# A change to a kernel

A Trainium2 kernel in raw Bass. Each change is traced through the code before it is run; then its result is given, and at the end why.

## The inputs

From the reference program:

~~~python
kernel_name = 'mk_hybrid_d1_jaxref_r4_2c368b'
~~~

The reference program's inputs, by name, type and shape:

~~~text
L0_attn_a_x: float32 [1, 2048, 512]
L0_attn_a_Wq: float32 [512, 512]
L0_attn_a_Wk: float32 [512, 512]
L0_attn_a_Wv: float32 [512, 512]
L0_attn_a_Wo: float32 [512, 512]
L0_attn_b_Wq: float32 [512, 2048]
L0_attn_b_Wk: float32 [512, 2048]
L0_attn_b_Wv: float32 [512, 2048]
L0_attn_b_conv_q_w: float32 [2048, 4]
L0_attn_b_conv_q_b: float32 [2048]
L0_attn_b_conv_k_w: float32 [2048, 4]
L0_attn_b_conv_k_b: float32 [2048]
L0_attn_b_conv_v_w: float32 [2048, 4]
L0_attn_b_conv_v_b: float32 [2048]
L0_attn_b_Wfa: float32 [512, 128]
L0_attn_b_Wfb: float32 [128, 2048]
L0_attn_b_A_log: float32 [16]
L0_attn_b_dt_bias: float32 [2048]
L0_attn_b_Wb: float32 [512, 16]
L0_attn_b_Wga: float32 [512, 128]
L0_attn_b_Wgb: float32 [128, 2048]
L0_attn_b_o_norm_w: float32 [128]
L0_attn_b_Wo: float32 [2048, 512]
L0_ffn_Wg: float32 [512, 8]
L0_ffn_bg: float32 [8]
L0_ffn_Wgate: float32 [6, 512, 256]
L0_ffn_bgate: float32 [6, 256]
L0_ffn_Wup: float32 [6, 512, 256]
L0_ffn_bup: float32 [6, 256]
L0_ffn_Wdown: float32 [6, 256, 512]
L0_ffn_bdown: float32 [6, 512]
L0_ffn_Ws_up: float32 [512, 512]
L0_ffn_bs_up: float32 [512]
L0_ffn_Ws_down: float32 [512, 512]
L0_ffn_bs_down: float32 [512]
~~~

## The kernel

This version passes the check below. Parts that the changes do not touch are left out, as marked.

~~~python
from contextlib import ExitStack, contextmanager
import concourse.bass as bass
from concourse import mybir
F32 = mybir.dt.float32
I32 = mybir.dt.int32
ALU = mybir.AluOpType
ACT = mybir.ActivationFunctionType
AX = mybir.AxisListType
P = 128
T = 2048
D = 512
NT = T // P
KC = D // P
EPS = 1e-5
NR = 6
NE = 8
FH = 256
HC = FH // P
SC = D // P
FT = 512
FN = T // FT
# ... lines 22 to 40 left out
K_ID, K_ONE, K_JM, K_MASK, K_EPS5, K_EPS6, K_JLT = 0, 128, 256, 260, 452, 453, 454
K_N = 518
def constants():
    import numpy as np
    c = np.zeros((P, K_N), np.float32)
    p = np.arange(P)
    c[:, K_ID:K_ID + P] = np.eye(P)
    c[:, K_ONE:K_ONE + P] = 1.0
# ... lines 49 to 60 left out
    for i in range(NE):
        for j in range(i):
            c[:, K_JLT + i * NE + j] = 1.0
    return c
class Order:
    def __init__(self, eng, sem, base=0):
        self.eng, self.sem, self.base, self.n = eng, sem, base, 0
    def done(self, ins):
        ins.then_inc(self.sem, 1)
        self.n += 1
        return self.n
    def wait(self, n=None):
        self.eng.wait_ge(self.sem, self.base + (self.n if n is None else n))
@contextmanager
def stage_semaphores(nc):
    used = []
    def sem(name):
        used.append(nc.alloc_semaphore(name=name))
        return used[-1]
    yield sem
    nc.clear_and_free_semaphores(used)
    nc.all_engine_barrier()
def norm_stage(nc, tag, x_sb, xnt, ps, cst, gram=False, source=None, constants_from=None, ahead=None, store_to=None):
    with ExitStack() as c2:
        sem = c2.enter_context(stage_semaphores(nc))
        sb = lambda n, s: c2.enter_context(nc.sbuf_tensor(tag + n, s, F32))
        st = sb("stats", [P, NT, 6])
        mv = sb("meanvar", [P, NT, 2])
        rstd = sb("rstd", [P, NT])
        shift = sb("shift", [P, NT])
        xn = sb("xn", [P, 2, D])
        order = sem(tag + "dve_order")
        var_ready = sem(tag + "var_ready")
        std_ready = sem(tag + "std_ready")
        xn_ready = [sem(tag + f"xn_ready{b}") for b in range(2)]
        xn_read = [sem(tag + f"xn_read{b}") for b in range(2)]
        bank_free = [sem(tag + f"bank_free{b}") for b in range(2)]
        x_in = [sem(tag + f"x_in{q}") for q in range(4)]
        const_in = sem(tag + "const_in")
        stored = sem(tag + "stored")
        with nc.Block() as block:
            @block.sync
            def _(sp):
                if constants_from is not None:
                    sp.dma_start(cst[:, :], constants_from).then_inc(const_in, 16)
                if source is not None:
                    for q in range(4):
                        sp.dma_start(x_sb[:, 4 * q:4 * q + 4, :],
                                     source.rearrange("(n p) d -> p n d", p=P)[:, 4 * q:4 * q + 4, :]).then_inc(x_in[q], 16)
                if ahead is not None:
                    ahead(sp)
                if store_to is not None:
                    for i in range(TN):
                        for b in range(2):
                            sp.wait_ge(bank_free[b], i + 1)
                        sp.dma_start(store_to[i], xnt[:, :, i * TT:(i + 1) * TT]).then_inc(stored, 16)
                    sp.dma_start(store_to[TN], xnt[:, :, 0:TT]).then_inc(stored, 16)
                    sp.wait_ge(stored, 16 * (TN + 1))
            @block.vector
            def _(dve):
                o = Order(dve, order)
                for i in range(NT):
                    if source is not None and i % 4 == 0:
                        dve.wait_ge(x_in[i // 4], 16)
                    o.done(dve.bn_stats(st[:, i, :], x_sb[:, i, :]))
                o.wait()
                for i in range(NT):
# ... lines 128 to 132 left out
                o.done(dve.scalar_tensor_tensor(shift[:, :], mv[:, :, 0], -1.0, rstd[:, :], ALU.mult, ALU.mult))
                o.wait()
                for b in range(2):
                    dve.tensor_scalar(xn[:, b, :], x_sb[:, b, :], rstd[:, b:b + 1], shift[:, b:b + 1],
                                      ALU.mult, ALU.add).then_inc(xn_ready[b], 1)
                with dve.Fori(1, NT // 2, 1) as ii:
                    for b in range(2):
                        i = ii * 2 + b
                        dve.wait_ge(xn_read[b], ii)
                        dve.tensor_scalar(xn[:, b, :], x_sb[:, i, :], rstd[:, bass.ds(i, 1)], shift[:, bass.ds(i, 1)],
                                          ALU.mult, ALU.add).then_inc(xn_ready[b], 1)
            @block.scalar
            def _(act):
# ... lines 146 to 148 left out
                act.activation(rstd[:, :], mv[:, :, 1], ACT.Sqrt, bias=cst[:, K_EPS5:K_EPS5 + 1]).then_inc(std_ready, 1)
                with act.Fori(0, NT // 2, 1) as ii:
                    for b in range(2):
                        i = ii * 2 + b
                        act.wait_ge(xn_read[b], ii + 1)
                        act.activation(xnt[:, :, bass.ds(i * P, P)],
                                       ps[:, b, :].rearrange("p (k t) -> p k t", k=KC), ACT.Copy).then_inc(bank_free[b], 1)
            @block.tensor
            def _(pe):
                def tile(ii, first):
                    for b in range(2):
# ... lines 160 to 166 left out
                        for k in range(KC):
                            last = pe.transpose(ps[:, b, k * P:(k + 1) * P], xn[:, b, k * P:(k + 1) * P],
                                                cst[:, K_ID:K_ID + P])
# ... lines 170 to 173 left out
                with pe.Fori(1, NT // 2, 1) as ii:
                    tile(ii, False)
def attention_stage(nc, x_sb, xnt, ps, cst, dram, ahead):
    with ExitStack() as c2:
        sem = c2.enter_context(stage_semaphores(nc))
        sb = lambda n, s: c2.enter_context(nc.sbuf_tensor("at_" + n, s, F32))
# ... lines 180 to 182 left out
        w_in = {n: sem("at_in_" + n) for n in w}
        g_ready, t1_ps, t1_ready, s_ps, neg_max, exp_ready, p_ready, r1_ps, r1_ready, m_ps, m_ready, order = (
            sem("at_" + n) for n in ("g_ready", "t1_ps", "t1_ready", "s_ps", "neg_max", "exp_ready", "p_ready",
                                     "r1_ps", "r1_ready", "m_ps", "m_ready", "order"))
        y_ps = [sem(f"at_y_ps{b}") for b in range(4)]
        y_read = [sem(f"at_y_read{b}") for b in range(4)]
        with nc.Block() as block:
            @block.sync
            def _(sp):
                for n in ("wk", "wq", "wo", "wvt"):
                    sp.dma_start(w[n][:, :, :], dram[n].rearrange("(k p) n -> p k n", p=P)).then_inc(w_in[n], 16)
                ahead(sp)
            @block.tensor
            def _(pe):
                def product(banks, lhs, rhs, signal):
                    for e in range(KC):
                        for k in range(KC):
                            last = pe.matmul(ps[:, banks + e, :], lhs[:, k, e * P:(e + 1) * P], rhs[:, k, :],
                                             start=(k == 0), stop=(k == KC - 1))
                        last.then_inc(signal, 1)
                pe.wait_ge(w_in["wk"], 16)
                pe.wait_ge(g_ready, KC)
                product(0, g, w["wk"], t1_ps)
                pe.wait_ge(w_in["wq"], 16)
                pe.wait_ge(t1_ready, KC)
                product(4, w["wq"], t1, s_ps)
                pe.wait_ge(w_in["wo"], 16)
                pe.wait_ge(p_ready, KC)
                product(0, pr, w["wo"], r1_ps)
                pe.wait_ge(w_in["wvt"], 16)
# ... lines 213 to 215 left out
                for i in range(NT):
# ... lines 217 to 219 left out
                    for k in range(KC):
                        last = pe.matmul(ps[:, b, :], xnt[:, k, i * P:(i + 1) * P], m[:, k, :],
# ... lines 222 to 224 left out
            def _(act):
                for e in range(KC):
                    act.activation(g[:, e, :], ps[:, 4 + e, :], ACT.Copy).then_inc(g_ready, 1)
                for e in range(KC):
                    act.wait_ge(t1_ps, e + 1)
                    act.activation(t1[:, e, :], ps[:, e, :], ACT.Copy).then_inc(t1_ready, 1)
                for e in range(KC):
                    act.wait_ge(neg_max, e + 1)
                    act.activation(pr[:, e, :], ps[:, 4 + e, :], ACT.Exp, bias=nmx[:, e:e + 1], scale=0.25,
                                   accum_out=rs[:, e:e + 1]).then_inc(exp_ready, 1)
                for e in range(KC):
                    act.wait_ge(r1_ps, e + 1)
                    act.activation(r1[:, e, :], ps[:, e, :], ACT.Copy).then_inc(r1_ready, 1)
                for e in range(KC):
                    act.wait_ge(m_ps, e + 1)
                    act.activation(m[:, e, :], ps[:, 4 + e, :], ACT.Copy).then_inc(m_ready, 1)
            @block.vector
            def _(dve):
                o = Order(dve, order)
                for e in range(KC):
                    dve.wait_ge(s_ps, e + 1)
                    o.done(dve.reduce_max(mx[:, e:e + 1], ps[:, 4 + e, :], AX.X))
                    o.wait()
                    dve.tensor_scalar(nmx[:, e:e + 1], mx[:, e:e + 1], -0.25, None, ALU.mult).then_inc(neg_max, 1)
                for e in range(KC):
                    dve.wait_ge(exp_ready, e + 1)
                    o.done(dve.reciprocal(rc[:, e:e + 1], rs[:, e:e + 1]))
                    o.wait()
                    dve.tensor_scalar(pr[:, e, :], pr[:, e, :], rc[:, e:e + 1], None, ALU.mult).then_inc(p_ready, 1)
                for i in range(NT):
                    b = i % 4
                    dve.wait_ge(y_ps[b], i // 4 + 1)
                    dve.tensor_tensor(x_sb[:, i, :], ps[:, b, :], x_sb[:, i, :], ALU.add).then_inc(y_read[b], 1)
def ffn_stage(nc, tag, x_sb, xnt, ps, cst, dram, store_to, wg, wu, wgu_in):
    with ExitStack() as c2:
        sem = c2.enter_context(stage_semaphores(nc))
        sb = lambda n, s: c2.enter_context(nc.sbuf_tensor(tag + n, s, F32))
        wd = sb("wdown", [P, NR, HC, D])
        wsu = sb("wsup", [P, KC, D])
        wsd = sb("wsdown", [P, SC, D])
        wr = sb("wrouter", [P, KC, NE])
        br = sb("brouter", [P, NE])
        bg = sb("bgate", [P, NR * HC])
# ... lines 268 to 405 stand in the diff
                col = lg[:, :, :].unsqueeze(2).broadcast_to([P, NT, NE, NE])
# ... lines 407 to 450 stand in the diff
        sb = lambda n, s: c2.enter_context(nc.sbuf_tensor("dl_" + n, s, F32))
        xt = sb("xt", [P, KC, TT])
        state = sb("state", [P, H, P])
        wab = sb("wab", [P, KC, 2 * P + H])
        wfb = sb("wfb", [P, H * P])
        wgb = sb("wgb", [P, H * P])
        wqkv = sb("wqkv", [P, 2, 3, KC, P])
        par = sb("par", [P, H, 17])
        nega = sb("nega", [P, H])
        onw = sb("onw", [P, 1])
        kq = sb("kq", [P, 2, NG, HJ, C])
        kk = sb("kk", [P, NG, HJ, C])
        dec = sb("dec", [P, NG, HJ, C])
        val = sb("val", [P, NG, P])
        amat = sb("amat", [P, NG, 2, C])
        bdt = sb("bdt", [P, NG, HJ, C])
        bda = sb("bda", [P, NG, HJ, C])
        halo = sb("halo", [P, H, 3, 3])
        tot = sb("tot", [P, NG, HJ])
        kap = sb("kap", [P, 2 * NG])
        nkap = sb("nkap", [P, NG])
        oss = sb("oss", [P, NG])
        ofac = sb("ofac", [P, NG])
        fg = sb("fg", [P, 2, TT])
        beta = sb("beta", [H, TT])
        kapt = sb("kapt", [GH, 2, P])
        kb = sb("kb", [P, C])
        bb = sb("bb", [P, C])
        rbuf = sb("rbuf", [P, 2, P])
        ubuf = sb("ubuf", [P, 2, P])
        junk = sb("junk", [P, 2, P])
        waited = sb("waited", [P, HG + 3 * LEVELS1])
        ubd = sb("ubd", [P, HJ, P])
        tmp = sb("tmp", [P, 7188])
# ... lines 485 to 504 left out
        a_dram = nc.dram_tensor("akk_blocks", [HG, NC_, HJ, C, C], F32).ap()
        t_dram = nc.dram_tensor("t_blocks", [HG, NC_, HJ, C, C], F32).ap()
        k_dram = nc.dram_tensor("inverse_norms", [NG, P], F32).ap()
        b_dram = nc.dram_tensor("betas", [HG, NC_, HJ, C], F32).ap()
        ident = cst[:, K_ID:K_ID + P]
        names = """wab_in par_in wfb_in wgb_in const_ready xt_in fg_ps fg_ready beta_ps beta_ready beta_out beta_in halo_in halo_out proj_ps
# ... lines 511 to 513 left out
            o_scaled gate_ps gate_ready ot_ps ot_ready y_ps y_ready x_loaded x_stored unit_in dve_order act_order
            pool_order""".split()
        s = {n: sem("dl_" + n) for n in names}
        pair = lambda n: [sem(f"dl_{n}{b}") for b in range(2)]
        w_in, wo_in = pair("w_in"), pair("wo_in")
        kapt_out, kapt_in, a_out, a_in = pair("kapt_out"), pair("kapt_in"), pair("a_out"), pair("a_in")
        t_out, t_in = pair("t_out"), pair("t_in")
        with nc.Block() as block:
            @block.sync
            def _(sp):
# ... lines 524 to 528 left out
                for h in range(2):
                    sp.dma_start(wqkv[:, h], d["dw_qkv"][h]).then_inc(w_in[h], 16)
                    sp.dma_start(*((wfb[:], d["dwfb"]), (wgb[:], d["dwgb"]))[h]).then_inc((s["wfb_in"], s["wgb_in"])[h], 16)
                with sp.Fori(0, TN, 1) as i:
# ... lines 533 to 549 left out
                    for h in range(2, H):
                        sp.wait_ge(s["proj_ps"], i * H + (h - 1))
                        sp.dma_start(wqkv[:, h % 2], d["dw_qkv"][h]).then_inc(w_in[h % 2], 16)
# ... lines 553 to 561 left out
                    for h in range(2):
                        sp.wait_ge(s["proj_ps"], i * H + (H - 1 + h))
                        sp.dma_start(wqkv[:, h], d["dw_qkv"][h]).then_inc(w_in[h], 16)
# ... lines 565 to 581 left out
                    for n in range(2):
                        sp.dma_start(xio[:, n, :], x_in[bass.ds(i * TT + n * P, P), :]).then_inc(s["x_loaded"], 16)
# ... lines 584 to 587 left out
                    for n in range(2):
                        sp.dma_start(x_out[bass.ds(i * TT + n * P, P), :], xio[:, n, :]).then_inc(s["x_stored"], 16)
                sp.wait_ge(s["x_stored"], TN * 32 + 16)
                sp.wait_ge(s["xt_in"], (TN + 1) * 16)
                for h in range(2):
                    sp.wait_ge(w_in[h], (TN * (H // 2) + 1) * 16)
            @block.gpsimd
            def _(pool):
# ... lines 596 to 600 left out
                with pool.Fori(0, TN, 1) as i:
                    pool.wait_ge(s["y_ready"], i * 2 + 1)
                    o = Order(pool, s["pool_order"], i * POOL_PER_STEP)
                    ones = cst[:, K_ONE:K_ONE + 1].unsqueeze(2).broadcast_to([P, 3, 3])
                    def halo_in(h):
# ... lines 606 to 608 left out
                        pool.tensor_tensor(raw[h % 2][:, :, 0:3], halo[:, h], ones, ALU.mult).then_inc(s["halo_in"], 1)
                    def square(h):
# ... lines 611 to 615 left out
                        pool.tensor_tensor(sq[:, 0, :, j, :], k_, k_, ALU.mult)
                        pool.tensor_tensor(sq[:, 1, :, j, :], q_, q_, ALU.mult).then_inc(s["squared"], 1)
                    halo_in(0)
                    for h in range(H):
# ... lines 620 to 624 left out
                        pool.tensor_tensor(halo[:, h], tail, ones, ALU.mult).then_inc(s["halo_out"], 1)
# ... lines 626 to 629 left out
                    for hf in range(2):
# ... lines 631 to 638 left out
                        for j in range(HJ):
                            q = slice(C * j, C * j + C)
                            last = pool.tensor_tensor(bda[q, gs, j, :], amat[q, gs, 1, :],
                                                      kap[q, gs].unsqueeze(2).broadcast_to([C, GH, C]), ALU.mult)
# ... lines 643 to 649 left out
                        o.done(pool.tensor_tensor(z, z, b_.unsqueeze(2).broadcast_to(block_), ALU.mult))
                        o.wait()
                        o.done(pool.tensor_tensor(b_, k_, b_, ALU.mult))
                        pool.wait_ge(a_in[hf], (i + 1) * 16)
                        o.wait()
                        o.done(pool.tensor_tensor(n_, n_, k_.unsqueeze(2).broadcast_to(block_), ALU.mult))
                        o.wait()
                        o.done(pool.tensor_tensor(n_, n_, b_.unsqueeze(1).broadcast_to(block_), ALU.mult))
                        for r in range(C - 1):
                            part = [64, r + 1, C - 1 - r]
                            o.wait()
                            o.done(pool.tensor_tensor(zt_[:, 0:r + 1, r + 1:C], z[:, 0:r + 1, r:r + 1].broadcast_to(part),
                                                      n_[:, r:r + 1, r + 1:C].broadcast_to(part), ALU.mult))
                            o.wait()
                            ins = pool.tensor_tensor(z[:, 0:r + 1, r + 1:C], z[:, 0:r + 1, r + 1:C],
                                                     zt_[:, 0:r + 1, r + 1:C], ALU.subtract)
# ... lines 666 to 671 left out
            def _(act):
                act.wait_ge(s["par_in"], 16)
                act.activation(nega[:, :], par[:, :, 16], ACT.Exp).then_inc(s["act_order"], 1)
                act.wait_ge(s["act_order"], 1)
                act.activation(nega[:, :], nega[:, :], ACT.Copy, scale=-1.0).then_inc(s["act_order"], 1)
                act.wait_ge(s["act_order"], 2)
                with act.Fori(0, TN, 1) as i:
# ... lines 679 to 681 left out
                    act.activation(fg[:, :, :], ps[:, 4, :].rearrange("p (a t) -> p a t", a=2),
                                   ACT.Copy).then_inc(s["fg_ready"], 1)
                    act.wait_ge(s["beta_ps"], i + 1)
                    act.activation(beta[:, :], ps[0:H, 7, 0:TT], ACT.Sigmoid).then_inc(s["beta_ready"], 1)
                    def silu(h):
# ... lines 687 to 690 left out
                        act.activation(by_head(kq[:, 1], h), chunks(cv[h % 2][:, 0]), ACT.Silu)
                        act.activation(by_head(kk, h), chunks(cv[h % 2][:, 1]), ACT.Silu)
                        act.activation(vt[:, :, j, :], chunks(cv[h % 2][:, 2]), ACT.Silu).then_inc(s["silu_done"], 1)
                    def v_rows(hg):
                        act.wait_ge(s["v_ps"], i * HG + (hg + 1))
                        for n in range(2):
                            g0 = hg * NC_ + n * 4
                            last = act.activation(val[:, g0:g0 + 4, :], ps[:, 4 + n, :].rearrange("p (c v) -> p c v", c=4),
                                                  ACT.Copy)
                        last.then_inc(s["v_rows"], 1)
                    def softplus(hg):
# ... lines 702 to 708 left out
                        lo.done(act.activation(sp_w, sp_w, ACT.Exp, scale=-1.0))
                        lo.wait()
                        lo.done(act.activation(sp_ln, sp_w, ACT.Ln, bias=cst[:, K_ONE:K_ONE + 1]))
                    def decay(hg):
                        act.wait_ge(s["sp_sum"], i * HG + (hg + 1))
                        for h in range(HJ * hg, HJ * hg + HJ):
                            last = act.activation(by_head(dec, h), by_head(dec, h), ACT.Exp, scale=nega[:, h:h + 1])
                        last.then_inc(s["decay_ready"], 1)
                    def roots(hf):
                        act.wait_ge(s["sums_ps"], i * HG + 2 * (hf + 1))
                        act.activation(kap_half(hf), sums[:, :, GH * hf:GH * hf + GH], ACT.Sqrt,
                                       bias=cst[:, K_EPS6:K_EPS6 + 1]).then_inc(s["roots_ready"], 1)
                    def norms_by_group(hf):
                        act.wait_ge(s["kapt_ps"], i * 2 + (hf + 1))
                        act.activation(kapt[:, hf, :], ps[0:GH, 6, P:2 * P], ACT.Copy).then_inc(s["kapt_ready"], 1)
                    def late_keys(hf):
                        act.wait_ge(s["tot_ready"], i * 2 + (hf + 1))
                        act.wait_ge(s["kap_ready"], i * 2 + (hf + 1))
                        for n in range(4):
                            act.wait_ge(s["kkt_ps"], i * 8 + (4 * hf + n + 1))
                            for m in range(4):
                                g = GH * hf + 4 * n + m
                                last = act.activation(kkt[:, g, :], ps[:, KKT_BANK[hf][n], m * P:(m + 1) * P], ACT.Copy,
                                                      scale=kap[:, g:g + 1])
                            last.then_inc(s["kkt_read"], 1)
                    def gate(hg, u):
# ... lines 735 to 737 left out
                        act.activation(sg[hg % 2][:, 2 * u:2 * u + 2, :], ps[:, 4, :].rearrange("p (h t) -> p h t", h=2),
                                       ACT.Sigmoid).then_inc(s["gate_ready"], 1)
                    def recurrence(hf):
                        for m in range(GH + 1):
                            n = GH * hf + m
                            if m < GH:
# ... lines 744 to 750 left out
                                act.activation(ubuf[:, m % 2, :], ps[:, 1, 0:P], ACT.Copy).then_inc(s["u_ready"], 1)
# ... lines 752 to 761 left out
                    def o_root(hf):
                        act.wait_ge(s["ofac_var"], i * 2 + (hf + 1))
                        f = ofac[:, GH * hf:GH * hf + GH]
                        act.activation(f, f, ACT.Sqrt, bias=cst[:, K_EPS5:K_EPS5 + 1]).then_inc(s["ofac_std"], 1)
                    for h in range(H):
# ... lines 767 to 774 left out
                        for a in range(3):
                            act.activation(cv[b][:, a], ps[:, 2 * b + a // 2, (a % 2) * TT:(a % 2 + 1) * TT], ACT.Identity,
                                           bias=par[:, h, 12 + a:13 + a], scale=par[:, h, 4 * a + 3:4 * a + 4])
                        act.activation(by_head(dec, h), chunks(ps[:, 2 * b + 1, TT:2 * TT]), ACT.Identity,
                                       bias=par[:, h, 15:16]).then_inc(s["proj_read"], 1)
# ... lines 780 to 811 left out
            def _(dve):
                dve.wait_ge(s["const_ready"], 1)
                dve.memset(state[:], 0.0).then_inc(s["y_ready"], 1)
                def carry(col):
                    dve.tensor_tensor(waited[:, col:col + 1], cst[:, K_ONE:K_ONE + 1], cst[:, K_ONE:K_ONE + 1], ALU.mult)
                with dve.Fori(0, TN, 1) as i:
# ... lines 818 to 840 left out
                    def softplus(hg):
# ... lines 842 to 848 left out
                        dve.scalar_tensor_tensor(by_group(dec, hg), by_group(dec, hg), 0.0, sp_ln,
                                                 ALU.max, ALU.add).then_inc(s["sp_sum"], 1)
                    def level(lv, g0, g1, bank, ready, done, last_done, col):
# ... lines 852 to 854 left out
                        if lv == 0:
# ... lines 856 to 860 left out
                            dve.tensor_tensor(kq[:, 1, gs], kq[:, 1, gs], dec[:, gs], ALU.mult).then_inc(done, 1)
# ... lines 862 to 879 left out
                        dve.tensor_tensor(left, left, right, ALU.mult).then_inc(done, 1)
# ... lines 881 to 887 left out
                    def inverse_norms(hf):
# ... lines 889 to 892 left out
                        dve.tensor_scalar(nkap[:, gs], kap[:, gs], -1.0, None, ALU.mult).then_inc(s["kap_ready"], 1)
# ... lines 894 to 896 left out
                    def o_factor(hf):
# ... lines 898 to 902 left out
                        dve.scalar_tensor_tensor(f, f, 1.0 / (P * P), kapq, ALU.mult, ALU.mult).then_inc(s["ofac_var"], 1)
                    def o_scale(hf):
# ... lines 905 to 911 left out
                        for hg in (2 * hf, 2 * hf + 1):
                            gs = slice(hg * NC_, (hg + 1) * NC_)
                            dve.tensor_tensor(val[:, gs, :], val[:, gs, :],
                                              ofac[:, gs].unsqueeze(2).broadcast_to([P, NC_, P]),
                                              ALU.mult).then_inc(s["o_scaled"], 1)
                    def turned(hg, cc):
                        dve.wait_ge(s["ot_ps"], i * 8 + (2 * hg + cc + 1))
                        dve.wait_ge(s["gate_ready"], i * 8 + (2 * hg + 2))
                        dve.scalar_tensor_tensor(
                            ot[:, HJ * hg:HJ * hg + HJ, cc * P:cc * P + P],
                            ps[:, turn_bank(hg, cc), :].rearrange("p (j t) -> p j t", j=HJ), onw[:, 0:1],
                            sg[hg % 2][:, :, cc * P:cc * P + P], ALU.mult, ALU.mult).then_inc(s["ot_ready"], 1)
                    def recurrence(hf):
                        decayed = {}
                        for m in range(GH + 2):
                            n = GH * hf + m
                            if m < GH:
# ... lines 929 to 932 left out
                                dve.scalar_tensor_tensor(rbuf[:, m % 2, :], ps[:, 0, 0:P], nkap[:, g:g + 1], val[:, g, :],
                                                         ALU.mult, ALU.add).then_inc(s["r_ready"], 1)
                            if 1 <= m <= GH:
# ... lines 936 to 938 left out
                                dve.tensor_tensor(st, st, ps[:, 3, :].rearrange("p (h v) -> p h v", h=HJ),
                                                  ALU.add).then_inc(s["s_read"], 1)
                            if m < GH:
# ... lines 942 to 945 left out
                                decayed[m] = o.done(dve.tensor_tensor(
                                    st, st, tot[:, step_group(n), :].unsqueeze(2).broadcast_to([P, HJ, P]), ALU.mult))
# ... lines 948 to 985 left out
                    for n in range(2):
                        dve.tensor_tensor(xio[:, n, :], ps[:, 6 + n, :], xio[:, n, :], ALU.add).then_inc(s["y_ready"], 1)
                    assert o.n == DVE_PER_STEP, o.n
            @block.tensor
            def _(pe):
                pe.wait_ge(s["wab_in"], 16)
                with pe.Fori(0, TN, 1) as i:
# ... lines 993 to 1003 left out
                    def project(h):
                        b = h % 2
                        pe.wait_ge(w_in[b], (i * (H // 2) + (h // 2 + 1)) * 16)
# ... lines 1007 to 1017 left out
                    def group(hg):
# ... lines 1019 to 1030 left out
                        for w in range(2):
                            for c in range(NC_):
                                col = w * NG + hg * NC_ + c
                                last = pe.matmul(ps[:, 6, col:col + 1], sq[:, w, c].rearrange("p j t -> p (j t)"),
                                                 cst[:, K_ONE:K_ONE + 1], start=True, stop=True)
# ... lines 1036 to 1071 left out
                    def gate(hg, u):
# ... lines 1073 to 1076 left out
                        if 2 * hg + u > 0:
                            pe.wait_ge(s["gate_ready"], i * 8 + (2 * hg + u))
# ... lines 1079 to 1083 left out
                    def turn(hg, cc):
                        t = 2 * hg + cc
                        pe.wait_ge(s["o_scaled"], i * HG + (hg + 1))
                        pe.wait_ge(s["gate_ready"], i * 8 + (4 if hg < 2 else 8))
# ... lines 1088 to 1171 left out
                    pe.wait_ge(s["gate_ready"], i * 8 + 4)
# ... lines 1173 to 1190 left out
def program(nc, d, out, until=9):
    with ExitStack() as ctx:
        sem = lambda n: ctx.enter_context(nc.semaphore(n))
        ps = ctx.enter_context(nc.psum_tensor("psum", [P, 8, 512], F32))
        cst = ctx.enter_context(nc.sbuf_tensor("constants_sb", [P, K_N], F32))
        x1 = nc.dram_tensor("x_after_attention", [T, D], F32).ap()
        x2 = nc.dram_tensor("x_after_experts", [T, D], F32).ap()
        x3 = nc.dram_tensor("x_after_delta", [T, D], F32).ap()
        xnt_dram = nc.dram_tensor("xn_transposed", [TN + 1, P, KC, TT], F32).ap()
        def gates_weights(c2, n):
            wg = c2.enter_context(nc.sbuf_tensor(f"wgate{n}", [P, NR, KC, FH], F32))
            wu = c2.enter_context(nc.sbuf_tensor(f"wup{n}", [P, NR, KC, FH], F32))
            wgu_in = sem(f"wgu_in{n}")
            def ahead(sp):
                sp.dma_start(wg[:], d["wgate"]).then_inc(wgu_in, 16)
                sp.dma_start(wu[:], d["wup"]).then_inc(wgu_in, 16)
            return wg, wu, wgu_in, ahead
        with ExitStack() as c2:
            x_sb = c2.enter_context(nc.sbuf_tensor("x1_sb", [P, NT, D], F32))
            xnt = c2.enter_context(nc.sbuf_tensor("xnt1_sb", [P, KC, T], F32))
            wg, wu, wgu_in, ahead = gates_weights(c2, 1)
            norm_stage(nc, "n1_", x_sb, xnt, ps, cst, gram=True, source=d["x"], constants_from=d["constants"])
            attention_stage(nc, x_sb, xnt, ps, cst, d, ahead)
            norm_stage(nc, "n2_", x_sb, xnt, ps, cst)
            ffn_stage(nc, "f1_", x_sb, xnt, ps, cst, d, x2 if until > 1 else out, wg, wu, wgu_in)
            if until == 1:
                return
            norm_stage(nc, "n3_", x_sb, xnt, ps, cst, store_to=xnt_dram)
        delta_stage(nc, x2, x3 if until > 2 else out, xnt_dram, ps, cst, d)
        if until == 2:
            return
        with ExitStack() as c2:
            x_sb = c2.enter_context(nc.sbuf_tensor("x3_sb", [P, NT, D], F32))
            xnt = c2.enter_context(nc.sbuf_tensor("xnt3_sb", [P, KC, T], F32))
            wg, wu, wgu_in, ahead = gates_weights(c2, 2)
            norm_stage(nc, "n4_", x_sb, xnt, ps, cst, source=x3, ahead=ahead)
            ffn_stage(nc, "f2_", x_sb, xnt, ps, cst, d, out, wg, wu, wgu_in)
def arrange(inputs):
    import numpy as np
# ... lines 1230 to 1236 stand in the diff
    d["router"] = rows(f["ffn_Wg"], KC)
    d["brouter"] = np.broadcast_to(f["ffn_bg"], (P, NE))
    d["wgate"] = f["ffn_Wgate"].reshape(NR, KC, P, FH).transpose(2, 0, 1, 3)
    d["wup"] = f["ffn_Wup"].reshape(NR, KC, P, FH).transpose(2, 0, 1, 3)
    d["wdown"] = f["ffn_Wdown"].reshape(NR, HC, P, D).transpose(2, 0, 1, 3)
    d["wsup"], d["wsdown"] = rows(f["ffn_Ws_up"], KC), rows(f["ffn_Ws_down"], SC)
    d["bgate"] = f["ffn_bgate"].reshape(NR * HC, P).T
    d["bup"] = f["ffn_bup"].reshape(NR * HC, P).T
    d["bsup"] = f["ffn_bs_up"].reshape(SC, P).T
    d["bdown"] = np.concatenate([f["ffn_bdown"], f["ffn_bs_down"][None]])
    heads = lambda a: a.reshape(KC, P, H, P).transpose(2, 1, 0, 3)
    d["dw_qkv"] = np.stack([heads(f["attn_b_Wq"]), heads(f["attn_b_Wk"]), heads(f["attn_b_Wv"])], 2)
    per = [f[f"attn_b_conv_{n}_w"].reshape(H, P, 4).transpose(1, 0, 2) for n in "qkv"]
    per += [f[f"attn_b_conv_{n}_b"].reshape(H, P, 1).transpose(1, 0, 2) for n in "qkv"]
    per += [f["attn_b_dt_bias"].reshape(H, P, 1).transpose(1, 0, 2)]
    per += [np.broadcast_to(f["attn_b_A_log"][None, :, None], (P, H, 1))]
    d["dheads"] = np.concatenate(per, 2)
    d["dwa"] = np.concatenate([rows(f["attn_b_Wfa"], KC), rows(f["attn_b_Wga"], KC), rows(f["attn_b_Wb"], KC)], 2)
    d["dwfb"], d["dwgb"] = f["attn_b_Wfb"], f["attn_b_Wgb"]
    d["donorm"] = f["attn_b_o_norm_w"].reshape(P, 1)
    d["dwo"] = f["attn_b_Wo"].reshape(H // 2, 2, P, D).transpose(0, 2, 1, 3)
    return {k: np.ascontiguousarray(v) for k, v in d.items()}
def kernel(**inputs):
    import numpy as np
    import concourse.bacc as bacc
    from concourse.bass_utils import run_bass_kernel_spmd
    arrays = arrange(inputs)
    nc = bacc.Bacc("TRN2", target_bir_lowering=False, num_devices=1)
    d = {n: nc.dram_tensor("in_" + n, a.shape, mybir.dt.from_np(a.dtype), kind="ExternalInput").ap()
         for n, a in arrays.items()}
    out = nc.dram_tensor("out", (T, D), F32, kind="ExternalOutput").ap()
    program(nc, d, out)
    r = run_bass_kernel_spmd(nc, [{"in_" + n: a for n, a in arrays.items()}], core_ids=[0])
    return r.results[0]["out"].reshape(1, T, D)
~~~

## The check

Each version is built for the chip and then run in the instruction-level simulator with its race detector on. The run must end, and the outputs must be finite and agree with the reference within bounds. A version can fail by a data race, a semaphore race, a deadlock, NaN or inf, wrong values, a read of memory that it has not written, or a refusal by the build. The simulator fills memory that was never written with NaN and refuses most reads of bytes that still belong to an earlier tile.

## Change 1, to the kernel above

~~~diff
--- before.py
+++ after.py
@@ -268,138 +268,146 @@
         bu = sb("bup", [P, NR * HC])
         bs = sb("bshared", [P, SC])
         bd = sb("bdown", [NR + 1, D])
-        sel = sb("select", [NE, NR, P])
         wt = sb("weights_t", [NE, T])
-        wts = sb("weights_t_step", [NE, FT])
-        wb = sb("weights_b", [P, NR, FT])
+        wb = sb("weights_b", [P, 2, NR, FT])
         act_g = sb("act_g", [P, 2, FT])
         hid = sb("hidden", [P, 2, FT])
         lg = sb("logits", [P, NT, NE])
         pw = sb("probs", [P, NT, NE])
         mxl = sb("max", [P, NT])
         sm = sb("sum", [P, NT])
-        cmp_a = act_g[:, :, :].rearrange("p a (b c d) -> p (a b) c d", c=NE, d=NE)
-        cmp_b = hid[:, :, :].rearrange("p a (b c d) -> p (a b) c d", c=NE, d=NE)
-        names = ("w_in", "wr_in", "wd_in", "wsh_in", "order", "logits_ps", "logits_max", "exp_ready", "probs_ready", "wt_ps",
-                 "wt_ready", "acc_ps", "acc_read", "stored", "wts_ready", "bcast_ps", "bcast_ready", "step_read")
-        (w_in, wr_in, wd_in, wsh_in, order, logits_ps, logits_max, exp_ready, probs_ready, wt_ps, wt_ready, acc_ps,
-         acc_read, stored, wts_ready, bcast_ps, bcast_ready, step_read) = (sem(tag + n) for n in names)
+        rank = sb("rank", [P, NT, NE])
+        wtp = sb("weights_by_tile", [P, P])
+        cmp_a, cmp_b = (wb[:, 0, 2 * n:2 * n + 2, :].rearrange("p a (b c d) -> p (a b) c d", c=NE, d=NE) for n in range(2))
+        names = ("w_in", "wr_in", "wd_in", "wsu_in", "wsd_in", "wb_in", "wt_out", "order", "logits_ps", "logits_max",
+                 "exp_ready", "probs_ready", "wt_ps", "wt_ready", "acc_ps", "acc_read", "stored", "gated")
+        (w_in, wr_in, wd_in, wsu_in, wsd_in, wb_in, wt_out, order, logits_ps, logits_max, exp_ready, probs_ready, wt_ps,
+         wt_ready, acc_ps, acc_read, stored, gated) = (sem(tag + n) for n in names)
         up_ps, gate_ready, hid_ready, hid_read = ([sem(tag + f"{n}{b}") for b in range(2)]
                                                   for n in ("up_ps", "gate_ready", "hid_ready", "hid_read"))
-        units = [(n, c) for n in range(NR) for c in range(HC)] + [(NR, c) for c in range(SC)]
+        units = [(NR, c) for c in range(SC)] + [(n, c) for n in range(NR) for c in range(HC)]
         NU = len(units)
-        per_slot = NU // 2
+        ALL = FN * NU
+        routed = lambda v: NR * HC * (v // NU) + max(v % NU - SC, 0)
+        wt_dram = nc.dram_tensor(tag + "weights_by_expert", [NT, NE, P], F32).ap()
         x_dram = store_to.rearrange("(n p) d -> n p d", p=P)
         with nc.Block() as block:
             @block.sync
             def _(sp):
                 sp.dma_start(wr[:, :, :], dram["router"]).then_inc(wr_in, 16)
                 sp.dma_start(br[:, :], dram["brouter"]).then_inc(wr_in, 16)
-                for dst, name in ((bg, "bgate"), (bu, "bup"), (bs, "bsup"), (bd, "bdown"), (sel, "select")):
+                sp.dma_start(wsu[:], dram["wsup"]).then_inc(wsu_in, 16)
+                for dst, name in ((bg, "bgate"), (bu, "bup"), (bs, "bsup"), (bd, "bdown")):
                     sp.dma_start(dst[:], dram[name]).then_inc(w_in, 16)
+                sp.dma_start(wsd[:], dram["wsdown"]).then_inc(wsd_in, 16)
                 sp.dma_start(wd[:], dram["wdown"]).then_inc(wd_in, 16)
-                sp.dma_start(wsu[:], dram["wsup"]).then_inc(wsh_in, 16)
-                sp.dma_start(wsd[:], dram["wsdown"]).then_inc(wsh_in, 16)
-                with sp.Fori(0, FN, 1) as s:
-                    sp.wait_ge(acc_read, s * 4 + 5)
+                sp.wait_ge(wt_ready, 1)
+                sp.dma_start(wt_dram.rearrange("i e t -> (i e) t"), wtp[:, :]).then_inc(wt_out, 16)
+                sp.wait_ge(wt_out, 16)
+                def spread(s):
+                    if s >= 2:
+                        for b in range(2):
+                            sp.wait_ge(hid_ready[b], (s - 1) * NU // 2)
+                    for n in range(NR):
+                        sp.dma_start(wb[:, s % 2, n, :].rearrange("p (i t) -> p i t", t=P),
+                                     wt_dram[4 * s:4 * s + 4, n, :].unsqueeze(0).broadcast_to([P, 4, P])).then_inc(wb_in, 16)
+                spread(0)
+                sp.dma_start(wt[:, :].rearrange("e (i t) -> e i t", t=P), wt_dram.rearrange("i e t -> e i t")).then_inc(w_in, 16)
+                spread(1)
+                for s in range(FN):
                     for i in range(4):
+                        sp.wait_ge(acc_read, s * 4 + i + 1)
                         sp.dma_start(x_dram[s * 4 + i], x_sb[:, s * 4 + i, :]).then_inc(stored, 16)
+                    if s + 2 < FN:
+                        spread(s + 2)
                 sp.wait_ge(stored, 16 * NT)
             @block.tensor
             def _(pe):
+                def up(v):
+                    s, (n, c) = v // NU, units[v % NU]
+                    b = v % 2
+                    if v == 0:
+                        pe.wait_ge(wsu_in, 16)
+                    if v == SC:
+                        pe.wait_ge(wgu_in, 16 * 2)
+                    if v == SC + 1:
+                        pe.wait_ge(wt_ready, 1)
+                    if v >= 2:
+                        pe.wait_ge(hid_ready[b], v // 2)
+                    for k in range(KC):
+                        lhs = wg[:, n, k, c * P:(c + 1) * P] if n < NR else wsu[:, k, c * P:(c + 1) * P]
+                        last = pe.matmul(ps[:, 2 * b, :], lhs, xnt[:, k, s * FT:(s + 1) * FT],
+                                         start=(k == 0), stop=(k == KC - 1))
+                    if n < NR:
+                        for k in range(KC):
+                            last = pe.matmul(ps[:, 2 * b + 1, :], wu[:, n, k, c * P:(c + 1) * P],
+                                             xnt[:, k, s * FT:(s + 1) * FT], start=(k == 0), stop=(k == KC - 1))
+                    last.then_inc(up_ps[b], 1)
+                def down(v):
+                    s, u = v // NU, v % NU
+                    n, c = units[u]
+                    b = v % 2
+                    pe.wait_ge(hid_ready[b], v // 2 + 1)
+                    if v == 0:
+                        pe.wait_ge(wsd_in, 16)
+                        pe.wait_ge(logits_max, 1)
+                    if v == SC:
+                        pe.wait_ge(wd_in, 16)
+                    for i in range(4):
+                        if u == 0 and s > 0:
+                            pe.wait_ge(acc_read, 4 * (s - 1) + i + 1)
+                        rhs = wd[:, n, c, :] if n < NR else wsd[:, c, :]
+                        last = pe.matmul(ps[:, 4 + i, :], hid[:, b, i * P:(i + 1) * P], rhs,
+                                         start=(u == 0), stop=False)
+                    last.then_inc(hid_read[b], 1)
+                    if u == NU - 1:
+                        if s == 0:
+                            pe.wait_ge(w_in, 16 * 5)
+                        for i in range(4):
+                            pe.matmul(ps[:, 4 + i, :], wt[0:NR + 1, s * FT + i * P:s * FT + (i + 1) * P], bd[:, :],
+                                      start=False, stop=True).then_inc(acc_ps, 1)
                 pe.wait_ge(wr_in, 32)
                 for i in range(NT):
                     for k in range(KC):
-                        last = pe.matmul(ps[:, 0, i * NE:(i + 1) * NE], xnt[:, k, i * P:(i + 1) * P], wr[:, k, :],
+                        last = pe.matmul(ps[:, 4, i * NE:(i + 1) * NE], xnt[:, k, i * P:(i + 1) * P], wr[:, k, :],
                                          start=(k == 0), stop=(k == KC - 1))
                 last.then_inc(logits_ps, 1)
-                pe.wait_ge(probs_ready, 1)
-                for i in range(NT):
-                    last = pe.transpose(ps[0:NE, 4 + i // 4, (i % 4) * P:(i % 4 + 1) * P], pw[:, i, :],
-                                        cst[:, K_ID:K_ID + P])
-                    if i < 3:
-                        last.then_inc((hid_read[0], hid_read[1], acc_ps)[i], 1)
-                last.then_inc(wt_ps, 1)
-                pe.wait_ge(w_in, 16 * 5)
-                with pe.Fori(0, FN, 1) as s:
-                    pe.wait_ge(wts_ready, s + 1)
-                    for n in range(NR):
-                        if n >= 4:
-                            pe.wait_ge(bcast_ready, s * NR + n - 3)
-                        if n == 0:
-                            pe.wait_ge(hid_ready[0], s * per_slot + 1)
-                            pe.wait_ge(hid_ready[1], s * per_slot + 1)
-                        last = pe.matmul(ps[:, n % 4, :], sel[:, n, :], wts[:, :],
-                                         start=True, stop=True)
-                        last.then_inc(bcast_ps, 1)
-                    pe.wait_ge(bcast_ready, s * NR + NR)
-                    def up(u):
-                        n, c = units[u]
-                        b = u % 2
-                        if u == 0:
-                            pe.wait_ge(wgu_in, 16 * 2)
-                        if n == NR and c == 0:
-                            pe.wait_ge(wsh_in, 16 * 2)
-                        pe.wait_ge(hid_ready[b], s * per_slot + 1 + u // 2)
-                        for k in range(KC):
-                            lhs = wg[:, n, k, c * P:(c + 1) * P] if n < NR else wsu[:, k, c * P:(c + 1) * P]
-                            last = pe.matmul(ps[:, 2 * b, :], lhs, xnt[:, k, bass.ds(s * FT, FT)],
-                                             start=(k == 0), stop=(k == KC - 1))
-                        if n < NR:
-                            for k in range(KC):
-                                last = pe.matmul(ps[:, 2 * b + 1, :], wu[:, n, k, c * P:(c + 1) * P],
-                                                 xnt[:, k, bass.ds(s * FT, FT)], start=(k == 0), stop=(k == KC - 1))
-                        last.then_inc(up_ps[b], 1)
-                    def down(u):
-                        n, c = units[u]
-                        b = u % 2
-                        pe.wait_ge(hid_ready[b], s * per_slot + 1 + (u // 2 + 1))
-                        if u == 0:
-                            pe.wait_ge(wd_in, 16)
-                            pe.wait_ge(acc_read, s * 4 + 1)
-                        for i in range(4):
-                            rhs = wd[:, n, c, :] if n < NR else wsd[:, c, :]
-                            last = pe.matmul(ps[:, 4 + i, :], hid[:, b, i * P:(i + 1) * P], rhs,
-                                             start=(u == 0), stop=False)
-                        last.then_inc(hid_read[b], 1)
-                    up(0)
-                    for u in range(1, NU):
-                        up(u)
-                        down(u - 1)
-                    down(NU - 1)
-                    for i in range(4):
-                        last = pe.matmul(ps[:, 4 + i, :], wts[0:NR + 1, i * P:(i + 1) * P], bd[:, :],
-                                         start=False, stop=True)
-                    last.then_inc(acc_ps, 1)
+                up(0)
+                for v in range(1, ALL):
+                    up(v)
+                    if v == SC:
+                        pe.wait_ge(probs_ready, 1)
+                        pe.transpose(ps[:, 3, 0:P], pw[:, :, :].rearrange("p i e -> p (i e)"),
+                                     cst[:, K_ID:K_ID + P]).then_inc(wt_ps, 1)
+                    down(v - 1)
+                down(ALL - 1)
             @block.scalar
             def _(act):
-                act.wait_ge(logits_max, 1)
-                act.activation(pw[:, :, :], lg[:, :, :], ACT.Exp).then_inc(exp_ready, 1)
-                with act.Fori(0, FN, 1) as s:
-                    for n in range(NR):
-                        act.wait_ge(bcast_ps, s * NR + n + 1)
-                        act.activation(wb[:, n, :], ps[:, n % 4, :], ACT.Copy).then_inc(bcast_ready, 1)
-                    for u in range(NU):
-                        n, c = units[u]
-                        b = u % 2
-                        act.wait_ge(up_ps[b], s * per_slot + (u // 2 + 1))
-                        if n < NR:
-                            act.wait_ge(hid_ready[b], s * per_slot + 1 + u // 2)
-                            act.activation(act_g[:, b, :], ps[:, 2 * b, :], ACT.Silu,
-                                           bias=bg[:, n * HC + c:n * HC + c + 1]).then_inc(gate_ready[b], 1)
-                        else:
-                            act.wait_ge(hid_read[b], s * per_slot + 1 + u // 2)
-                            act.activation(hid[:, b, :], ps[:, 2 * b, :], ACT.Silu,
-                                           bias=bs[:, c:c + 1]).then_inc(hid_ready[b], 1)
+                act.wait_ge(w_in, 16 * 4)
+                for v in range(ALL):
+                    n, c = units[v % NU]
+                    b = v % 2
+                    if v == 2:
+                        act.wait_ge(logits_max, 1)
+                        act.activation(pw[:, :, :], lg[:, :, :], ACT.Exp).then_inc(exp_ready, 1)
+                    act.wait_ge(up_ps[b], v // 2 + 1)
+                    if n < NR:
+                        if v >= 2:
+                            act.wait_ge(hid_ready[b], v // 2)
+                        act.activation(act_g[:, b, :], ps[:, 2 * b, :], ACT.Silu,
+                                       bias=bg[:, n * HC + c:n * HC + c + 1]).then_inc(gate_ready[b], 1)
+                    else:
+                        if v >= 2:
+                            act.wait_ge(hid_read[b], v // 2)
+                        act.activation(hid[:, b, :], ps[:, 2 * b, :], ACT.Silu,
+                                       bias=bs[:, c:c + 1]).then_inc(hid_ready[b], 1)
             @block.vector
             def _(dve):
                 o = Order(dve, order)
                 step = lambda ins: (o.done(ins), o.wait())
                 dve.wait_ge(wr_in, 32)
                 dve.wait_ge(logits_ps, 1)
-                lgp = ps[:, 0, 0:NT * NE].rearrange("p (i e) -> p i e", e=NE)
-                for n, started in enumerate((hid_ready[0], hid_ready[1], acc_read)):
-                    dve.tensor_copy(wts[0:1, n:n + 1], cst[0:1, K_ONE:K_ONE + 1]).then_inc(started, 1)
+                lgp = ps[:, 4, 0:NT * NE].rearrange("p (i e) -> p i e", e=NE)
                 step(dve.tensor_tensor(lg[:, :, :], lgp, br[:, :].unsqueeze(1).broadcast_to([P, NT, NE]), ALU.add))
                 step(dve.tensor_reduce(mxl[:, :], lg[:, :, :], AX.X, ALU.max))
                 row = lg[:, :, :].unsqueeze(3).broadcast_to([P, NT, NE, NE])
@@ -407,44 +415,40 @@
                 earlier = cst[:, K_JLT:K_JLT + NE * NE].rearrange("p (c d) -> p c d", c=NE).unsqueeze(1)
                 dve.tensor_tensor(cmp_a, col, row, ALU.is_gt)
                 step(dve.tensor_tensor(cmp_b, col, row, ALU.is_equal))
+                dve.tensor_tensor(lg[:, :, :], lg[:, :, :], mxl[:, :].unsqueeze(2).broadcast_to([P, NT, NE]),
+                                  ALU.subtract).then_inc(logits_max, 1)
                 step(dve.tensor_tensor(cmp_b, cmp_b, earlier.broadcast_to([P, NT, NE, NE]), ALU.mult))
                 step(dve.tensor_tensor(cmp_a, cmp_a, cmp_b, ALU.add))
-                ahead = hid[:, 0, 0:NT * NE].rearrange("p (i e) -> p i e", e=NE)
-                step(dve.tensor_reduce(ahead, cmp_a, AX.X, ALU.add))
-                step(dve.tensor_scalar(ahead, ahead, float(NR) - 0.5, None, ALU.is_lt))
-                dve.tensor_tensor(lg[:, :, :], lg[:, :, :], mxl[:, :].unsqueeze(2).broadcast_to([P, NT, NE]),
-                                  ALU.subtract).then_inc(logits_max, 1)
+                step(dve.tensor_reduce(rank[:, :, :], cmp_a, AX.X, ALU.add))
+                step(dve.tensor_scalar(rank[:, :, :], rank[:, :, :], float(NR) - 0.5, None, ALU.is_lt))
                 dve.wait_ge(exp_ready, 1)
-                step(dve.tensor_tensor(pw[:, :, :], pw[:, :, :], ahead, ALU.mult))
+                step(dve.tensor_tensor(pw[:, :, :], pw[:, :, :], rank[:, :, :], ALU.mult))
                 step(dve.tensor_reduce(sm[:, :], pw[:, :, :], AX.X, ALU.add))
                 step(dve.reciprocal(sm[:, :], sm[:, :]))
                 step(dve.tensor_tensor(pw[:, :, :], pw[:, :, :], sm[:, :].unsqueeze(2).broadcast_to([P, NT, NE]),
                                        ALU.mult))
                 dve.memset(pw[:, :, NR:NR + 1], 1.0).then_inc(probs_ready, 1)
                 dve.wait_ge(wt_ps, 1)
-                for q in range(4):
-                    last = dve.tensor_copy(wt[:, q * FT:(q + 1) * FT], ps[0:NE, 4 + q, :])
-                last.then_inc(wt_ready, 1)
-                dve.wait_ge(wt_ready, 1)
-                dve.wait_ge(w_in, 16 * 5)
-                with dve.Fori(0, FN, 1) as s:
-                    dve.wait_ge(acc_ps, s + 1)
-                    dve.tensor_copy(wts[:, :], wt[:, bass.ds(s * FT, FT)]).then_inc(wts_ready, 1)
-                    dve.wait_ge(bcast_ready, s * NR + NR)
-                    for u in range(NR * HC):
-                        n, c = units[u]
-                        b = u % 2
-                        dve.wait_ge(up_ps[b], s * per_slot + (u // 2 + 1))
-                        dve.wait_ge(gate_ready[b], s * NR + (u // 2 + 1))
+                dve.tensor_copy(wtp[:, :], ps[:, 3, 0:P]).then_inc(wt_ready, 1)
+                for v in range(ALL):
+                    s, (n, c) = v // NU, units[v % NU]
+                    b = v % 2
+                    if n < NR:
+                        dve.wait_ge(up_ps[b], v // 2 + 1)
+                        dve.wait_ge(gate_ready[b], (routed(v) - b) // 2 + 1)
                         dve.scalar_tensor_tensor(act_g[:, b, :], ps[:, 2 * b + 1, :], bu[:, n * HC + c:n * HC + c + 1],
-                                                 act_g[:, b, :], ALU.add, ALU.mult).then_inc(step_read, 1)
-                        dve.wait_ge(step_read, s * NR * HC + (u + 1))
-                        dve.wait_ge(hid_read[b], s * per_slot + 1 + u // 2)
-                        dve.tensor_tensor(hid[:, b, :], act_g[:, b, :], wb[:, n, :], ALU.mult).then_inc(hid_ready[b], 1)
-                    dve.wait_ge(acc_ps, s + 2)
-                    for i in range(4):
-                        dve.tensor_tensor(x_sb[:, s * 4 + i, :], ps[:, 4 + i, :], x_sb[:, s * 4 + i, :],
-                                          ALU.add).then_inc(acc_read, 1)
+                                                 act_g[:, b, :], ALU.add, ALU.mult).then_inc(gated, 1)
+                        if c == 0:
+                            dve.wait_ge(wb_in, 16 * (s * NR + n + 1))
+                        dve.wait_ge(gated, routed(v) + 1)
+                        dve.wait_ge(hid_read[b], v // 2)
+                        dve.tensor_tensor(hid[:, b, :], act_g[:, b, :], wb[:, s % 2, n, :], ALU.mult).then_inc(hid_ready[b], 1)
+                    if v % NU == 0 and s > 0 or v == ALL - 1:
+                        e = s - 1 if v < ALL - 1 else s
+                        for i in range(4):
+                            dve.wait_ge(acc_ps, 4 * e + i + 1)
+                            dve.tensor_tensor(x_sb[:, e * 4 + i, :], ps[:, 4 + i, :], x_sb[:, e * 4 + i, :],
+                                              ALU.add).then_inc(acc_read, 1)
 def delta_stage(nc, x_in, x_out, xnt_dram, ps, cst, d):
     with ExitStack() as c2:
         sem = c2.enter_context(stage_semaphores(nc))
@@ -1230,7 +1234,6 @@
     f = {k.split("L0_")[1]: np.asarray(v) for k, v in inputs.items()}
     rows = lambda a, k: a.reshape(k, P, -1).transpose(1, 0, 2)
     d = {"constants": constants(), "x": f["attn_a_x"][0]}
-    d["select"] = np.repeat(np.eye(NE, NR, dtype=np.float32)[:, :, None], P, 2)
     d["unit"] = np.broadcast_to(np.eye(C, dtype=np.float32), (P, C, C))
     d["wq"], d["wk"], d["wo"] = f["attn_a_Wq"], f["attn_a_Wk"], f["attn_a_Wo"]
     d["wvt"] = f["attn_a_Wv"].T
~~~

### Trace

**Step 1. Hunks in order.**
- Buffers: `sel` and `wts` go; `wb` becomes [P,2,NR,FT]; `rank` and `wtp` are new; `cmp_a`, `cmp_b` move from `act_g`/`hid` to `wb[:,0]`.
- Semaphores: `wsu_in`, `wsd_in`, `wb_in`, `wt_out`, `gated` are new; the `wts`/`bcast` ones go.
- Units: shared first (4), then 12 routed; NU=16, ALL=64, loops unrolled.
- sync: weights go to `wt_dram`, come back through `spread(s)` and into `wt`; output stores per tile.
- tensor: logits in bank 4, one transpose into bank 3, bias from `wt`.
- scalar: exp at v=2; no broadcast copies.
- vector: early `logits_max`, copy to `wtp`, unrolled gating, per-tile residual.
- `arrange`: `select` dropped.

**Step 2. Does it fit?** Per partition: x_sb and xnt 65536, wg and wu 49152, constants 2072, wd 24576, wsu and wsd 16384, wr/br/bg/bu/bs/bd 2320, wt 8192, wb 24576, act_g and hid 8192, lg/pw/rank/wtp 2048, mxl/sm 128. The sum is 203176 against about 212992. It fits by more than 9 KiB.

**Step 3. Top-k scratch.** Each `cmp` view holds 2×512 = 1024 = 16·8·8 elements. Could `spread(0)` overwrite `wb[:,0]` while it is scratch? The queue first has `sp.wait_ge(wt_ready, 1)`, incremented by the `wtp` copy, which follows the stepped `tensor_reduce(rank...)`. The scratch is dead by then. The early `lg` subtract follows the stepped `is_equal`, and only ACT's exp reads `lg` later, after `logits_max`.

**Step 4. Transpose and the DRAM trip.** `pw` as [128, (i e)=128] turns into rows (i e), columns t, which is `wt_dram.rearrange("i e t -> (i e) t")`. The write is awaited through `wt_out` 16 before any read back. Row e=6 holds 1.0 from the memset, so `wt[0:NR+1]` supplies the shared bias factor. Bank 3 is free at v=4: odd shared units write bank 2 only, and `up(5)` has `pe.wait_ge(wt_ready, 1)`. Both the values and the bank hold.

**Step 5. Start-up deadlock?** PE runs up0, up1, down0, up2, down1, up3, down2, up4, transpose, down3. `down(0)` needs `logits_max`, which DVE gives from `logits_ps` alone. ACT at v=2 does exp first, then waits `hid_read[0]` ≥ 1, given by down0. `up(4)` needs `hid_ready[0]` ≥ 2, from ACT v=2, so exp has been issued. DVE then reaches `probs_ready`, and the transpose goes on. There is no cycle.

**Step 6. Unit counts.** `up(v)` waits `hid_ready[b]` ≥ v//2, so banks 2b and 2b+1 of v−2 have been read. At v=4, `routed` is 0 and the gate wait is 1; at v=20, `routed` is 12 and the gate wait is 7, the first after six; at v=63, `routed` is 47, giving (47−1)//2+1 = 24 = 6·4. `hid_ready` has two incrementers, ACT and DVE. DVE v=4 needs `up_ps[0]` ≥ 3, which needs `hid_ready[0]` ≥ 2; ACT v=16 needs `hid_read[0]` ≥ 8, after DVE v=14. The order of the increments is forced.

**Step 7. Accumulator hand-over.** `down(15)` is issued after `up(16)` and gives `acc_ps` 1..4, one per bank. DVE at v=16 adds and increments `acc_read`; `down(16)` waits `4*(s-1)+i+1` for each bank. At the end, v=63 waits 13..16. Bank 4's first `start=True` in `down(0)` follows the read of logits through `logits_max`. The bias matmul and DVE touch one bank only in sequence.

**Step 8. `w_in` with five increments.** ACT waits 64 and PE 80. Could the fifth DMA, into `wt`, fill ACT's 64? It is issued after `wt_ready`, which depends on `exp_ready`, which ACT issues only after passing its 64. This closes. DVE's read of `bu` is covered through `gate_ready`.

**Step 9. `wb_in`.** `spread(0)` issues six DMAs back to back, all with `.then_inc(wb_in, 16)`; the `wt` load and `spread(1)` follow with no wait for completion, since `if s >= 2` skips one. So up to twelve DMAs may be in flight on this one semaphore. DVE waits in between: `dve.wait_ge(wb_in, 16 * (s * NR + n + 1))`, thus 16 at v=4, 32 at v=6, up to 96 at v=14. Does value 16 mean that the n=0 slab has landed? The Trainium skill's DMA page says that each SDMA engine posts its own +1 and completion is not FIFO per issuing engine, and that two in-flight DMAs sharing one semaphore can fill each other's count. With k=16, n=1's early engines can bring the value to 16 while one engine of n=0 still writes. Nothing else orders `wb[:,0,0,:]` before the read in `tensor_tensor(hid...)`.

**Step 10. Is there another line that closes it?** `gated` and `hid_read` say nothing of DMA. PE's `w_in` 80 concerns the bias loads and the `wt` load, and comes later, in `down(15)`. At s=1 the waits 112..192 meet `spread(1)` and possibly `spread(2)`, which waits on `hid_ready` 8, not on `wb_in`. Even the wait of 96 can be filled in part by `spread(1)`. The printed code elsewhere gives separate semaphores, `x_in[q]` for four such DMAs, or waits for a total. The finding stands: intermediate waits that different increments can meet.

**Step 11. Slot reuse of `wb`.** `spread(2)` waits both `hid_ready[b]` ≥ 8, so all routed units 4..15 have read `wb[:,0]`. `spread(3)` waits 16 each. The overwrite is ordered. The `broadcast_to` source repeats elements, which a DMA source may do.

**Step 12. Weighing.** Capacity, banks, deadlock and counts close. The remaining fault is the shared `wb_in`, first met by the wait of 16 at v=4 while later slab DMAs are in flight. The same place implies an unordered read of `wb`, but the ambiguous wait is its cause and comes first. Values would probably be right if the queue happened to complete in order, which leaves some chance of a pass. The forecast is a semaphore race on `wb_in`.

Verdict before the run: it fails with a semaphore race (chance of passing: 27 in 100).

### Result

The version failed with a semaphore race.

~~~text
SemaphoreRace: DVE (I-1967) waits for semaphore $106 f1_wb_in >= 16, which can be met by SP (I-739) (incremented it to 16) and also by SP (I-744) (incremented it to 96): on hardware the wait may pass after either.
~~~

## Trying a fix

Step 9 found this: the wait `f1_wb_in` >= 16 is v=4's; I-739 and I-744, which reach 16 and 96, are likely the first and sixth slab DMAs of `spread(0)`. The repair needs one semaphore per slab and slot, because `spread(1)` is also in flight.

~~~diff
--- before.py
+++ after.py
@@ -280,7 +280,8 @@
         wtp = sb("weights_by_tile", [P, P])
         cmp_a, cmp_b = (wb[:, 0, 2 * n:2 * n + 2, :].rearrange("p a (b c d) -> p (a b) c d", c=NE, d=NE) for n in range(2))
-        names = ("w_in", "wr_in", "wd_in", "wsu_in", "wsd_in", "wb_in", "wt_out", "order", "logits_ps", "logits_max",
+        names = ("w_in", "wr_in", "wd_in", "wsu_in", "wsd_in", "wt_out", "order", "logits_ps", "logits_max",
                  "exp_ready", "probs_ready", "wt_ps", "wt_ready", "acc_ps", "acc_read", "stored", "gated")
-        (w_in, wr_in, wd_in, wsu_in, wsd_in, wb_in, wt_out, order, logits_ps, logits_max, exp_ready, probs_ready, wt_ps,
+        wb_in = [[sem(tag + f"wb_in{a}_{n}") for n in range(NR)] for a in range(2)]
+        (w_in, wr_in, wd_in, wsu_in, wsd_in, wt_out, order, logits_ps, logits_max, exp_ready, probs_ready, wt_ps,
          wt_ready, acc_ps, acc_read, stored, gated) = (sem(tag + n) for n in names)
         up_ps, gate_ready, hid_ready, hid_read = ([sem(tag + f"{n}{b}") for b in range(2)]
@@ -311,5 +312,5 @@
                     for n in range(NR):
                         sp.dma_start(wb[:, s % 2, n, :].rearrange("p (i t) -> p i t", t=P),
-                                     wt_dram[4 * s:4 * s + 4, n, :].unsqueeze(0).broadcast_to([P, 4, P])).then_inc(wb_in, 16)
+                                     wt_dram[4 * s:4 * s + 4, n, :].unsqueeze(0).broadcast_to([P, 4, P])).then_inc(wb_in[s % 2][n], 16)
                 spread(0)
                 sp.dma_start(wt[:, :].rearrange("e (i t) -> e i t", t=P), wt_dram.rearrange("i e t -> e i t")).then_inc(w_in, 16)
@@ -440,5 +441,5 @@
                                                  act_g[:, b, :], ALU.add, ALU.mult).then_inc(gated, 1)
                         if c == 0:
-                            dve.wait_ge(wb_in, 16 * (s * NR + n + 1))
+                            dve.wait_ge(wb_in[s % 2][n], 16 * (s // 2 + 1))
                         dve.wait_ge(gated, routed(v) + 1)
                         dve.wait_ge(hid_read[b], v // 2)
~~~

Each semaphore now has one DMA in flight. The second, from `spread(2)` or `spread(3)`, follows `hid_ready` at 8 or 16, hence after DVE's earlier wait on it. Counts are 16 and 32. Eleven more semaphores are allocated in each expert stage and freed at its end; the printed delta stage holds many more names. A second fault hidden behind the first remains the main risk, though the other counts traced close. Chance of passing: 84 in 100.

The patched version passed the check.

The run confirms that one semaphore per slot and expert removes the ambiguous wait and that no other fault stops the simulator; the patched version was not run on a chip. This cures the fault. The slabs are still awaited one at a time and `spread(1)` still goes out early, so the change keeps its overlap and gives up only eleven semaphores in each expert stage. One semaphore per slab and slot is not the only repair: by the rule, one per slot would also do if DVE waited for all six slabs of its spread before the first read. The printed code shows no second place to mend.

## Why change 1 failed

The rule is the Trainium skill's DMA page: each participating engine posts its own +1, completion is not FIFO per issuing engine, and a later DMA's early completions can fill a shared count. A chip could read stale data: the page reports that from this pattern in one test program on trn2. How often it would happen here is not run.

Before the change, ACT filled `wb` by copies counted in `bcast_ready`, with no DMA.

The trace in hindsight. The forecast was right. Step 9 decided it, and step 10 holds: `gated`, `hid_read` and `w_in` order nothing about the slabs. Step 11 is what lets two uses share one semaphore in the patched version, since `spread(2)` and `spread(3)` wait for the readers of their slot. That wait orders the overwrite after the readers; it orders it after the earlier DMA into the slot only once DVE's waits can be trusted, as in the patched version. The result bears out step 12 that the ambiguous wait comes first. Step 12 was wrong to draw a chance of passing from values that come out right: the message rejects the wait for what may meet it on hardware, not for a value. The patched version keeps the remaining structure, so steps 2 to 8 fit its pass in the simulator.

To carry over. When a change streams several DMAs onto one semaphore and the consumer waits for intermediate multiples of 16, check whether the later DMAs can be in flight at that wait. If they can, give each in-flight buffer its own semaphore, or wait for the total of all that can have been issued by then, or issue the later DMA only after that wait or after the DMAs that it counts have completed.
